# A change to a kernel

A Trainium2 kernel in raw Bass. Each change is traced through the code before it is run; then its result is given, and at the end why.

## The inputs

From the reference program:

~~~python
kernel_name = 'mk_macaron_d2_jaxref_r8_976b86'
~~~

The reference program's inputs, by name, type and shape:

~~~text
L0_attn_x: float32 [2, 1024, 128]
L0_attn_Wi: float32 [256, 128]
L0_attn_bi: float32 [128]
L0_attn_Wf: float32 [256, 128]
L0_attn_bf: float32 [128]
L0_attn_Wg: float32 [256, 128]
L0_attn_bg: float32 [128]
L0_attn_Wo: float32 [256, 128]
L0_attn_bo: float32 [128]
L0_attn_Weg: float32 [128, 128]
L0_attn_beg: float32 [128]
L0_attn_gamma: float32 [128]
L0_attn_beta: float32 [128]
L0_ffn_Wqkv: float32 [6, 128, 3072]
L0_ffn_q_scale: float32 [6, 64]
L0_ffn_k_scale: float32 [6, 64]
L0_ffn_Wo: float32 [6, 1024, 128]
L0_ffn_ln_g: float32 [6, 128]
L0_ffn_ln_b: float32 [6, 128]
L0_ffn_W1: float32 [6, 128, 682]
L0_ffn_b1: float32 [6, 682]
L0_ffn_W2: float32 [6, 341, 128]
L0_ffn_b2: float32 [6, 128]
L1_attn_weight_qkv: float32 [128, 384]
L1_attn_out_w: float32 [128, 128]
L1_attn_out_b: float32 [128]
L1_ffn_wg1: float32 [128, 32]
L1_ffn_bg1: float32 [32]
L1_ffn_wg2: float32 [32, 40]
L1_ffn_bg2: float32 [40]
L1_ffn_We: float32 [20, 128, 128]
L1_ffn_be: float32 [20, 128]
~~~

## The kernel

This version passes the check below. Parts that the changes do not touch are left out, as marked.

~~~python
import itertools
from contextlib import ExitStack
import numpy as np
import concourse.bass as bass
from concourse import mybir
F32 = mybir.dt.float32
F16 = mybir.dt.float16
BF16 = mybir.dt.bfloat16
I32 = mybir.dt.int32
ALU = mybir.AluOpType
ACT = mybir.ActivationFunctionType
AX = mybir.AxisListType
P = 128
B, T = 2, 1024
# ... lines 15 to 23 left out
PAD = WIN + 1
# ... lines 25 to 28 left out
NEWTON, FIRST_OF_NEWTON = 9, 5
# ... lines 30 to 34 left out
    half = np.arange(0, DH, 2, dtype=np.float32)
# ... lines 36 to 54 left out
def rsqrt_steps(dve, done, at, y, v, t, first, part=None):
# ... lines 56 to 75 left out
def rsqrt_of(dve, done, at, total, floor, v, y, t, part):
    rsqrt_steps(dve, done, at, y, v, t,
                lambda: dve.scalar_tensor_tensor(out=v, in0=total, scalar=1e-24, in1=floor, op0=ALU.max, op1=ALU.add), part)
# ... lines 79 to 91 left out
    def sb(name, shape, dt=F32):
        return ctx.enter_context(nc.sbuf_tensor(name, shape, dt))
# ... lines 94 to 96 left out
    def sem(name):
        if not held:
            ctx.callback(give_back)
        held.append(nc.alloc_semaphore(name=name))
        return held[-1]
# ... lines 102 to 105 left out
def load_phase(nc, c, d, s, first):
    with ExitStack() as ctx:
        sb, ps, sem = scope(nc, ctx)
# ... lines 109 to 116 left out
        c.col = {name: DEPTH * LV + i for i, name in enumerate(single)}
        with nc.Block() as block:
# ... lines 119 to 142 left out
            def _(act):
# ... lines 144 to 160 left out
                act.copy(c.cols[:, :], turned_rows[:, :]).then_inc(copied, 1)
# ... lines 162 to 171 left out
def norm_phase(nc, c, name, src, dst, affine=None, beside=None):
    NGR = B * NG
    with ExitStack() as ctx:
        sb, ps, sem = scope(nc, ctx)
# ... lines 176 to 183 left out
        tok_ready, stat, aggr, var_ready, newton = sem(name + "tok_ready"), sem(name + "stat"), sem(name + "aggr"), sem(name + "var_ready"), sem(name + "newton")
        xn_ready, back_ready, out_done = sem(name + "xn_ready"), sem(name + "back_ready"), sem(name + "out_done")
        place = [(g // NG, PAD + (g % NG) * GT) for g in range(NGR)]
        with nc.Block() as block:
# ... lines 188 to 220 left out
            def _(act):
                for g, (b, s) in enumerate(place):
                    act.wait_ge(back_ready, g + 1)
                    if affine:
                        gain, offset = (c.cols[:, c.col[x]:c.col[x] + 1] for x in affine)
                        act.activation(dst[:, b, s:s + GT], back[g][:, :], ACT.Identity, bias=offset, scale=gain).then_inc(out_done, 1)
                    else:
                        act.copy(dst[:, b, s:s + GT], back[g][:, :]).then_inc(out_done, 1)
def residual_phase(nc, c, name, scale):
    with ExitStack() as ctx:
        _, _, sem = scope(nc, ctx)
        done = sem(name)
        with nc.Block() as block:
            @block.vector
            def _(dve):
                for b in range(B):
                    dve.scalar_tensor_tensor(out=c.X[:, b, PAD:PAD + T], in0=c.xA[:, b, PAD:PAD + T], scalar=scale, in1=c.X[:, b, PAD:PAD + T],
                                             op0=ALU.mult, op1=ALU.add).then_inc(done, 1)
# ... lines 239 to 241 left out
PAIRS_IN = TILES // 2
SPAN = 4
STAGES = TILES // (2 * SPAN)
GROUP = 2
GCOLS = GROUP * P
LAST = PAIRS_IN + 5
LATER = 2
RING = NW + 1
STEPS_AN_ITERATION = 21
FIRST_ITERATION, FIRST_SLOT = 24, 29
AHEAD = 32
# ... lines 253 to 259 stand in the diff
def pair_place(g):
    stage, layer, _, t = place(2 * g)
# ... lines 262 to 268 left out
def feeds_recurrence(g):
    return ends_pass(g) and g < PAIRS_IN // 2
def from_recurrence(g):
    return pair_ok(g) and g >= PAIRS_IN // 2 and pair_place(g)[1] == 0
def counted(of, limit):
    return list(itertools.accumulate(of(n) for n in range(limit)))
# ... lines 275 to 279 left out
FED = counted(feeds_recurrence, PAIRS_IN)
TAKEN = counted(from_recurrence, PAIRS_IN)
# ... lines 282 to 291 left out
def newton_runs(n):
    return NEWTON * (n if n < TILES else TILES + (n - TILES) // 2)
# ... lines 294 to 298 left out
    last = (t + 1) * P - 1 + FIRST_SLOT
# ... lines 300 to 304 left out
def prepares(f):
    return [t for t in range(NT) if prepared_at(t) == f]
# ... lines 307 to 320 left out
class MainSemaphores:
    def __init__(self, new):
        def sem(name):
            return new("m_" + name)
# ... lines 325 to 336 left out
        self.q_ssq, self.k_ssq, self.newton = sem("q_ssq"), sem("k_ssq"), sem("newton")
# ... lines 338 to 346 left out
        self.fx_ready, self.f_rows, self.f_taken, self.f_stat, self.f_aggr = sem("fx_ready"), sem("f_rows"), sem("f_taken"), sem("f_stat"), sem("f_aggr")
        self.table_loaded, self.f_xn, self.f_flipped = sem("table_loaded"), sem("f_xn"), sem("f_flipped")
        self.f_xnT, self.f_gate, self.f_gelu, self.f_lin = sem("f_xnT"), sem("f_gate"), sem("f_gelu"), sem("f_lin")
        self.f_prod, self.f_out, self.f_x = sem("f_prod"), sem("f_out"), sem("f_x")
# ... lines 351 to 360 stand in the diff
        self.tg_ready, self.es_ready, self.ex_ready = sem("tg_ready"), sem("es_ready"), sem("ex_ready")
        self.plus_one, self.gates_ready, self.parts_done, self.c_done, self.rn_done, self.h_ready = (
            sem("plus_one"), sem("gates_ready"), sem("parts_done"), sem("c_done"), sem("rn_done"), sem("h_ready"))
GATES = ("g", "i", "f", "o")
SIGMAS, PARTS, RN = 488, 496, 504
def tensor_program(pe, c, s):
    bank = c.bank
    qk = [bank[:, h * 512:(h + 1) * 512] for h in range(2)]
    vp, of = bank[:, 1024:1536], bank[:, 1536:2048]
    sc = bank[:, 2048:3072]
    ge, sb = bank[:, 3072:3584], bank[:, 3584:4096]
    let_go = {"qk": None, "sc": None, "vp": None, "of": None}
    def claim(name, semaphore, count):
        if let_go[name]:
            pe.wait_ge(*let_go[name])
        let_go[name] = semaphore, count
    def gate_of(k):
        j, r = divmod(k, AHEAD)
        return INPUTS + j % 2 * 4 * AHEAD + 4 * r
    def sigmoids_of(k):
        j, r = divmod(k, AHEAD)
        return INPUTS + j % 2 * 6 * AHEAD + 6 * r
    def ones(count, part, first=None):
# ... lines 384 to 388 left out
    def recur(k):
# ... lines 390 to 394 left out
        at, to = gate_of(k), sigmoids_of(k)
# ... lines 396 to 401 left out
        pe.wait_ge(s.ge_filled, filled)
# ... lines 403 to 405 left out
        pe.wait_ge(s.sb_filled, filled)
        for gate in range(3):
            cols = slice(to + gate * B, to + (gate + 1) * B)
# ... lines 409 to 419 left out
    def project_q(n, h, part=None):
# ... lines 421 to 431 left out
    def project_k(n, h, part=None):
# ... lines 433 to 441 left out
    def turn_q(n, half, part=None):
# ... lines 443 to 451 left out
    def turn_k(n, half, part=None):
# ... lines 453 to 462 left out
    def score(n, half, part=None):
# ... lines 464 to 484 left out
    def values(n, w, part=None):
# ... lines 486 to 502 left out
    def turn_probs(n, pc, part=None):
# ... lines 504 to 513 left out
    def attend(n, pc, part=None):
# ... lines 515 to 532 left out
    def turn_output(n):
# ... lines 534 to 536 left out
        pe.transpose(of[:, P:2 * P], c.at[:, :], c.ident[:, :]).then_inc(s.o_turned, 1)
# ... lines 538 to 563 left out
    def rows(g):
# ... lines 565 to 567 left out
        claim("of", s.f_taken, g + 1)
        for j in range(GROUP):
            last = pe.transpose(of[:, j * P:(j + 1) * P], c.fx[:, j, :], c.ident[:, :])
        last.then_inc(s.f_rows, 1)
        if feeds_recurrence(g - 1):
            t = pair_place(g - 1)[2]
            pe.wait_ge(s.ended, ENDED[g - 1])
            for j in range(GROUP):
                at = PAD + t * P
                last = pe.transpose(of[:, GCOLS + j * P:GCOLS + (j + 1) * P], c.X[:, j, at:at + P], c.ident[:, :])
            last.then_inc(s.a_rows, 1)
    def back(g):
# ... lines 580 to 582 left out
        if feeds_recurrence(g - 1):
            pe.wait_ge(s.a_xn, 2 * FED[g - 1])
            claim("of", s.a_ready, FED[g - 1])
        else:
            claim("of", s.f_xnT, g + 1)
        for j in range(GROUP):
            last = pe.transpose(of[:, j * P:(j + 1) * P], c.fxn[:, j, :], c.ident[:, :])
        last.then_inc(s.f_flipped, 1)
        if feeds_recurrence(g - 1):
# ... lines 592 to 608 stand in the diff
            return
        t = pair_place(g)[2]
        at = PAD + t * P
        pe.wait_ge(s.y_added, t + 1)
        claim("vp", s.y_taken, TAKEN[g])
        for j in range(GROUP):
            last = pe.transpose(vp[:, j * P:(j + 1) * P], c.xA[:, j, at:at + P], c.ident[:, :])
        last.then_inc(s.y_rows, 1)
    def y_back(f):
        g = f + 2
        if not from_recurrence(g):
            return
        pe.wait_ge(s.y_xn, 2 * TAKEN[g])
        claim("vp", s.y_ready, TAKEN[g])
        for j in range(GROUP):
            last = pe.transpose(vp[:, j * P:(j + 1) * P], c.yxn[:, j, :], c.ident[:, :])
        last.then_inc(s.y_flipped, 1)
    def b_rows(f):
        g = f + 2
        if not from_recurrence(g):
            return
        at = PAD + pair_place(g)[2] * P
        pe.wait_ge(s.y_in_x, TAKEN[g])
        claim("vp", s.b_taken, TAKEN[g])
        for j in range(GROUP):
            last = pe.transpose(vp[:, j * P:(j + 1) * P], c.X[:, j, at:at + P], c.ident[:, :])
        last.then_inc(s.b_rows, 1)
    def b_back(f):
        g = f + 2
        if not from_recurrence(g):
            return
        pe.wait_ge(s.b_xn, 2 * TAKEN[g])
        claim("vp", s.b_ready, TAKEN[g])
        for j in range(GROUP):
            last = pe.transpose(vp[:, j * P:(j + 1) * P], c.bxn[:, j, :], c.ident[:, :])
        last.then_inc(s.b_flipped, 1)
# ... lines 645 to 656 left out
    def lins(g):
# ... lines 658 to 663 left out
        for i, (at, w) in enumerate(FFC):
            out = (of[0:w, 0:GCOLS], of[0:w, GCOLS:], vp[0:w, 0:GCOLS])[i]
            last = pe.matmul(out, c.W1[stage % 2][:, at:at + w], c.fxnT[:, :], start=True, stop=True)
        last.then_inc(s.f_lin, 1)
    def contract(g, part=None):
# ... lines 669 to 671 left out
        if part != 1:
            pe.wait_ge(s.f_prod, 3 * g + 3)
            claim("of", s.f_x, g + 1)
        for i in range(3)[ones(3, part, 1)]:
            w = FFC[i][1]
            last = pe.matmul(of[:, GCOLS:], c.W2[stage % 2][0:w, i, :], c.fg[0:w, i, :], start=(i == 0), stop=(i == 2))
# ... lines 678 to 682 left out
    for f in range(LAST):
        i = 2 * f
        if not steps_run(f):
# ... lines 686 to 692 left out
            turn_output(i - 5)
# ... lines 694 to 700 stand in the diff
            turn_k(i - 3, 0)
            turn_k(i - 3, 1)
            values(i - 4, 3)
            y_rows(f - 1)
            score(i - 3, 0)
# ... lines 706 to 711 stand in the diff
            values(i - 3, 0)
            attend(i - 4, 1)
            values(i - 3, 1)
            y_back(f - 1)
# ... lines 716 to 730 stand in the diff
            project_q(i, 1)
# ... lines 732 to 759 left out
        turn_q(i - 3, 1, 0)
# ... lines 761 to 772 stand in the diff
        values(i - 4, 2, 1)
# ... lines 774 to 782 left out
        y_rows(f - 1)
# ... lines 784 to 788 left out
        project_q(i - 1, 1, 0)
# ... lines 790 to 795 stand in the diff
        step_e()
# ... lines 797 to 809 left out
        y_back(f - 1)
# ... lines 811 to 817 stand in the diff
        values(i - 3, 2, 1)
        turn_q(i - 2, 0)
# ... lines 820 to 825 stand in the diff
        turn_q(i - 2, 1, 0)
# ... lines 827 to 833 stand in the diff
        step_e()
# ... lines 835 to 846 left out
def vector_program(dve, c, s):
    bank = c.bank
    qk, vp, of, sc = bank[:, 0:1024], bank[:, 1024:1536], bank[:, 1536:2048], bank[:, 2048:3072]
# ... lines 850 to 854 left out
        return a.rearrange("p (h a d) -> p h a d", a=2, d=DH // 2)[:, :, ::-1, :]
# ... lines 856 to 862 stand in the diff
        if k < 0:
# ... lines 864 to 870 left out
        if i == 0 and t >= 2:
            dve.wait_ge(s.y_added, t - 1)
# ... lines 873 to 880 left out
        dve.tensor_reduce(c.z[:, 1, :, :].rearrange("p a b -> p (a b)"), parts.rearrange("p (q m) -> p m q", q=2), AX.X, ALU.add).then_inc(s.c_done, 1)
# ... lines 882 to 886 left out
        j = (k + 2) // AHEAD
        if (k + 2) % AHEAD == 0 and j < CHUNKS:
# ... lines 889 to 892 left out
        part = slice(i * INNER, (i + 1) * INNER)
# ... lines 894 to 923 left out
    def squares_q(n):
# ... lines 925 to 930 left out
        if n:
            dve.wait_ge(s.newton, newton_runs(n - 1) + 1)
        dve.tensor_reduce(c.ssq[:, 0:HEADS], heads(sq[:, 0:INNER])[:, :, 0:left_of(n)], AX.X, ALU.add).then_inc(s.q_ssq, 1)
    def squares_k(n):
# ... lines 935 to 940 left out
        if n:
            dve.wait_ge(s.newton, newton_runs(n - 1) + 1)
        dve.tensor_reduce(c.ssq[:, HEADS:2 * HEADS], heads(sq[:, INNER:])[:, :, 0:left_of(n)], AX.X, ALU.add).then_inc(s.k_ssq, 1)
    def norms(n, part):
        g = n // 2 - LATER
# ... lines 946 to 950 left out
        if part == 0 and n % 2 == 0 and pair_ok(g):
# ... lines 952 to 957 stand in the diff
        if not beside_steps(n):
            rsqrt_of(dve, s.newton, newton_runs(n), c.ssq[:, :], c.floor[:, :], c.nv[:, :], c.rnorm[:, :], c.ntmp[:, :], part)
        elif part == 0:
            dve.scalar_tensor_tensor(out=c.nv[:, :], in0=c.ssq[:, :], scalar=1e-24, in1=c.floor[:, :], op0=ALU.max, op1=ALU.add).then_inc(s.newton, 1)
            dve.wait_ge(s.newton, newton_runs(n) + 1)
            dve.tensor_scalar(c.rnorm[:, :].bitcast(I32), c.nv[:, :].bitcast(I32), -0.5, RSQRT_SEED, ALU.mult, ALU.add).then_inc(s.newton, 1)
# ... lines 964 to 980 left out
    def row_sums(n):
# ... lines 982 to 986 left out
        dve.tensor_reduce(c.rsum[n % 2][:, :].rearrange("p (q h) -> p q h", h=4),
                          c.probs[n % 2][:, :, :, :, :].rearrange("p q a h j -> p q h a j"), AX.XY, ALU.add).then_inc(s.summed, 1)
# ... lines 989 to 995 left out
    def residual(n):
# ... lines 997 to 1000 left out
        at, to = PAD + t * P, PAD + t % SPAN * P
# ... lines 1002 to 1006 left out
        dve.tensor_tensor(c.xB[:, b, to:to + P], of[:, P:2 * P], c.xA[:, b, at:at + P], ALU.add).then_inc(s.x_done, 1)
    def aggregates(to, x, stat, aggr, stats, past):
        for j in range(GROUP):
            dve.bn_stats(stats[:, j, :], x[:, j * P:(j + 1) * P]).then_inc(stat, 1)
        for j in range(GROUP):
            dve.wait_ge(stat, past + j + 1)
            dve.bn_aggr(to[:, 2 * j:2 * j + 2], stats[:, j, :]).then_inc(aggr, 1)
# ... lines 1014 to 1026 stand in the diff
                              ALU.subtract, ALU.mult).then_inc(done, 1)
    def normalise(g):
        if not pair_ok(g):
            return
        dve.wait_ge(s.newton, newton_runs(2 * (g + LATER)) + NEWTON)
        if g:
            dve.wait_ge(s.f_flipped, g)
        scaled(c.fxn, c.frow[:, 0:GCOLS], c.ssq[:, FFN_STATS:], c.rnorm[:, FFN_STATS:], s.f_xn)
        if feeds_recurrence(g - 1):
            if FED[g - 1] > 1:
                dve.wait_ge(s.a_flipped, FED[g - 1] - 1)
            scaled(c.axn, c.frow[:, GCOLS:], c.ssq[:, ROW_STATS:], c.rnorm[:, ROW_STATS:], s.a_xn)
    def y_statistics(f):
        g = f + 2
        if not from_recurrence(g):
# ... lines 1042 to 1091 stand in the diff
        layer = pair_place(g)[1]
        dve.wait_ge(s.f_lin, g + 1)
        for i in (2, 0, 1):
            w = FFC[i][1]
            lin = (of[0:w, 0:GCOLS], of[0:w, GCOLS:], vp[0:w, 0:GCOLS])[i]
            k = layer * LV + 3 + i
            dve.scalar_tensor_tensor(out=c.fg[0:w, i, :], in0=lin, scalar=c.cols[0:w, k:k + 1], in1=c.fg[0:w, i, :],
                                     op0=ALU.add, op1=ALU.mult).then_inc(s.f_prod, 1)
    def finish(g):
# ... lines 1101 to 1110 left out
        dve.scalar_tensor_tensor(out=c.xA[:, :, at:at + P], in0=of[:, GCOLS:].rearrange("p (b k) -> p b k", b=B), scalar=c.cols[:, k:k + 1],
                                 in1=c.xB[:, :, of_b:of_b + P], op0=ALU.add, op1=ALU.add).then_inc(s.f_x, 1)
        if ends_pass(g):
            dve.wait_ge(s.f_x, g + 1)
            dve.scalar_tensor_tensor(out=c.X[:, :, at:at + P], in0=c.xA[:, :, at:at + P], scalar=0.5, in1=c.X[:, :, at:at + P],
                                     op0=ALU.mult, op1=ALU.add).then_inc(s.ended, 1)
    step = Steps(recur)
    for f in range(LAST):
        i = 2 * f
        if not steps_run(f):
# ... lines 1121 to 1124 left out
            rotate_q(i - 2, 1)
            row_sums(i - 4)
# ... lines 1127 to 1132 stand in the diff
            y_statistics(f - 1)
# ... lines 1134 to 1159 stand in the diff
            largest(i - 2)
            continue
# ... lines 1162 to 1172 left out
        step()
        row_sums(i - 4)
# ... lines 1175 to 1180 stand in the diff
        rotate_k(i - 2, 1)
        step()
        statistics(f - 3)
        y_statistics(f - 1)
        squares_k(i - 2)
# ... lines 1186 to 1198 stand in the diff
        y_normalise(f - 1)
        centre(i - 3, 1)
# ... lines 1201 to 1219 stand in the diff
        step()
        multiply(f - 3)
        step()
        largest(i - 2)
def scalar_program(act, c, s):
    bank = c.bank
    qk, vp, of, sc = bank[:, 0:1024], bank[:, 1024:1536], bank[:, 1536:2048], bank[:, 2048:3072]
    ge, sb = bank[:, 3072:3584], bank[:, 3584:4096]
# ... lines 1228 to 1234 stand in the diff
        if k < 0:
            return
        at = INPUTS + k // AHEAD % 2 * 4 * AHEAD + 4 * (k % AHEAD)
        act.wait_ge(s.g_done, k + 1)
        act.activation(c.z[:, 0, 0, :], ge[:, at:at + B], ACT.Tanh).then_inc(s.tg_ready, 1)
    def recur(k):
# ... lines 1241 to 1243 left out
        j, r = divmod(k, AHEAD)
        at, to = INPUTS + j % 2 * 4 * AHEAD + 4 * r, INPUTS + j % 2 * 6 * AHEAD + 6 * r
        act.wait_ge(s.s_done, k + 1)
        act.activation(c.es[:, :], sb[:, to:to + 3 * B], ACT.Exp, scale=-1.0).then_inc(s.es_ready, 1)
        act.wait_ge(s.es_ready, k + 1)
        act.activation(c.sums[:, :], c.es[:, :], ACT.Copy, bias=1.0).then_inc(s.plus_one, 1)
# ... lines 1250 to 1253 left out
        if (k + 2) % AHEAD == 0 and j + 1 < CHUNKS:
# ... lines 1255 to 1300 left out
    def take_values(n, w):
# ... lines 1302 to 1309 left out
        act.copy(c.Vw[b][:, (NW * t + w) % RING, :], vp).then_inc(s.v_ready, 1)
    def take_probs(n, pc):
# ... lines 1312 to 1316 left out
        act.copy(c.PT[:, pc, :], vp).then_inc(s.pt_ready, 1)
    def take_output(n):
# ... lines 1319 to 1323 left out
        act.copy(c.at[:, :], of[:, 0:P]).then_inc(s.o_ready, 1)
    def take_weights(stage, half):
# ... lines 1326 to 1328 left out
        act.copy(c.WvT[:, half * HALF:(half + 1) * HALF, :], vp.rearrange("p (k m) -> p k m", m=P)).then_inc(s.wv_ready, 1)
    def keep_weights(stage, hq):
# ... lines 1331 to 1334 left out
        act.copy(c.Wvo[stage % 2][:, hq, :], vp).then_inc(s.wvo_ready, 1)
# ... lines 1336 to 1343 left out
    def scale(g):
# ... lines 1345 to 1348 left out
        if feeds_recurrence(g - 1):
            act.wait_ge(s.a_flipped, FED[g - 1])
# ... lines 1351 to 1353 left out
        act.activation(c.fxnT[:, :], of[:, 0:GCOLS], ACT.Identity, bias=c.cols[:, k + 1:k + 2], scale=c.cols[:, k:k + 1]).then_inc(s.f_xnT, 1)
        if feeds_recurrence(g - 1):
            t = pair_place(g - 1)[2]
            at = PAD + t * P
# ... lines 1358 to 1383 stand in the diff
    def take_y_back(i):
        g = i + 2
        if not from_recurrence(g):
            return
        past = TAKEN[g] - 1
        gain, offset = (c.cols[:, c.col[a]:c.col[a] + 1] for a in ("L0_attn_gamma", "L0_attn_beta"))
        act.wait_ge(s.y_flipped, past + 1)
        if past:
            act.wait_ge(s.y_in_x, past)
        act.activation(c.yl[:, :], vp[:, 0:GCOLS], ACT.Identity, bias=offset, scale=gain).then_inc(s.y_ready, 1)
    def take_b_rows(i):
        g = i + 2
        if not from_recurrence(g):
            return
        past = TAKEN[g] - 1
        act.wait_ge(s.b_rows, past + 1)
        if past:
            act.wait_ge(s.b_xn, 2 * past)
        act.copy(c.brow[:, :], vp[:, 0:GCOLS]).then_inc(s.b_taken, 1)
    def take_y_rows(i):
        g = i + 2
        if not from_recurrence(g):
            return
        past = TAKEN[g] - 1
        act.wait_ge(s.y_rows, past + 1)
        if past:
            act.wait_ge(s.y_xn, 2 * past)
        act.copy(c.yrow[:, :], vp[:, 0:GCOLS]).then_inc(s.y_taken, 1)
    def take_b_back(i):
        g = i + 2
        if not from_recurrence(g):
            return
        at = PAD + pair_place(g)[2] * P
        act.wait_ge(s.b_flipped, TAKEN[g])
        act.copy(c.xA[:, :, at:at + P], vp[:, 0:GCOLS].rearrange("p (b k) -> p b k", b=B)).then_inc(s.b_ready, 1)
    def gelu(g):
# ... lines 1420 to 1425 left out
        for i in (2, 0, 1):
            w = FFC[i][1]
            gate = (of[0:w, 0:GCOLS], of[0:w, GCOLS:], vp[0:w, 0:GCOLS])[i]
            k = layer * LV + 6 + i
            act.activation(c.fg[0:w, i, :], gate, ACT.Gelu, bias=c.cols[0:w, k:k + 1]).then_inc(s.f_gelu, 1)
        act.activation(c.scrap[:, :], c.ones[:, 0:1], ACT.Exp).then_inc(s.table_loaded, 1)
    beg = c.cols[:, c.col["L0_attn_beg"]:c.col["L0_attn_beg"] + 1]
    for vg in c.vg:
        for b in range(B):
            act.activation(vg[:, :].rearrange("p (k c) -> p c k", k=P)[:, B + b, :], c.ones[:, :], ACT.Identity, bias=beg, scale=0.0).then_inc(s.offset_in, 1)
    act.wait_ge(s.offset_in, 2 * B)
    step_g, step = Steps(recur_g), Steps(recur)
    for f in range(LAST):
        i = 2 * f
        if not steps_run(f):
# ... lines 1441 to 1448 left out
            evacuate(f - 1)
            keep_made(f - 1, 0)
# ... lines 1451 to 1477 stand in the diff
            square_q(i)
            continue
# ... lines 1480 to 1493 left out
        take_output(i - 5)
        exponent(i - 4)
# ... lines 1496 to 1505 stand in the diff
        square_k(i - 2)
        step_g()
# ... lines 1508 to 1514 stand in the diff
        take_y_rows(f - 1)
        take_k(i - 3, 1)
# ... lines 1517 to 1525 stand in the diff
        step_g()
        step()
# ... lines 1528 to 1531 left out
        take_values(i - 3, 1)
        step_g()
# ... lines 1534 to 1540 stand in the diff
        take_values(i - 3, 2)
        step_g()
# ... lines 1543 to 1554 stand in the diff
        gelu(f - 3)
# ... lines 1556 to 1561 left out
def pool_program(pool, c, s):
# ... lines 1563 to 1565 left out
    def shift(n):
# ... lines 1567 to 1573 left out
        if from_recurrence(g):
            pool.wait_ge(s.b_ready, TAKEN[g])
# ... lines 1576 to 1606 left out
    def add_q(n):
# ... lines 1608 to 1611 left out
        pool.tensor_tensor(t1, t1, t2[:, :], ALU.add).then_inc(s.q_sum, 1)
    def add_k(n):
# ... lines 1614 to 1617 left out
        pool.tensor_tensor(t1, t1, t2[:, :], ALU.add).then_inc(s.k_sum, 1)
    def norm_q(n):
        if not tile_ok(n):
            return
        pool.wait_ge(s.newton, NEWTON * (n + 1))
# ... lines 1623 to 1626 left out
    def norm_k(n):
        if not tile_ok(n):
            return
        pool.wait_ge(s.newton, NEWTON * (n + 1))
# ... lines 1631 to 1634 left out
    def fold_q(n):
        if not tile_ok(n) or not beside_steps(n):
            return
        x, past = heads(c.sq[:, 0:INNER]), FOLDS * (FOLDED[n] - 1)
        pool.wait_ge(s.q_sq, n + 1)
        for i in range(FOLDS):
# ... lines 1641 to 1643 left out
            pool.tensor_tensor(x[:, :, 0:w], x[:, :, 0:w], x[:, :, w:2 * w], ALU.add).then_inc(s.q_folded, 1)
    def fold_k(n):
        if not tile_ok(n) or not beside_steps(n):
            return
        x, past = heads(c.sq[:, INNER:]), FOLDS * (FOLDED[n] - 1)
        pool.wait_ge(s.k_sq, n + 1)
        for i in range(FOLDS):
# ... lines 1651 to 1653 left out
            pool.tensor_tensor(x[:, :, 0:w], x[:, :, 0:w], x[:, :, w:2 * w], ALU.add).then_inc(s.k_folded, 1)
    def root(n):
# ... lines 1656 to 1659 left out
        past = ROOT_STEPS * (FOLDED[n] - 1)
        pool.wait_ge(s.newton, newton_runs(n) + 2)
# ... lines 1662 to 1665 left out
        pool.tensor_scalar(u, t, scale * scale, scale * linear, ALU.mult, ALU.add).then_inc(s.root_step, 1)
# ... lines 1667 to 1669 left out
        pool.tensor_scalar(u, u, constant, None, ALU.add).then_inc(s.root_step, 1)
# ... lines 1671 to 1677 left out
        pool.tensor_scalar(t, t, -0.5, 1.5, ALU.mult, ALU.add).then_inc(s.root_step, 1)
        pool.wait_ge(s.root_step, past + 9)
        pool.tensor_tensor(y, t, y, ALU.mult).then_inc(s.newton, NEWTON - 2)
# ... lines 1681 to 1687 left out
    def shift_rows(g):
# ... lines 1689 to 1692 left out
        if g:
            pool.wait_ge(s.f_rows, g)
# ... lines 1695 to 1708 left out
    def add_h(f):
        for t in range(NT):
            if added_at(t) == f:
                at = PAD + t * P
                pool.wait_ge(s.h_ready, P * (t + 1))
                pool.tensor_tensor(c.xA[:, :, at:at + P], c.h[t % 2][:, :, :], c.xA[:, :, at:at + P], ALU.add).then_inc(s.y_added, 1)
    def add_y(f):
# ... lines 1716 to 1719 left out
        pool.wait_ge(s.y_ready, TAKEN[g])
        pool.tensor_tensor(c.X[:, :, at:at + P], c.X[:, :, at:at + P], c.yl[:, :].rearrange("p (b k) -> p b k", b=B), ALU.add).then_inc(s.y_in_x, 1)
    pool.memset(c.ssq[:, :], 1.0).then_inc(s.cleared, 1)
    pool.memset(c.floor[:, 0:2 * HEADS], 0.0).then_inc(s.cleared, 1)
    pool.memset(c.floor[:, 2 * HEADS:], 1e-5).then_inc(s.cleared, 1)
# ... lines 1725 to 1883 left out
        sb, ps, sem = scope(nc, ctx)
# ... lines 1885 to 1924 left out
def main_phase(nc, c, s):
    with ExitStack() as ctx:
        sb, ps, sem = scope(nc, ctx)
# ... lines 1928 to 1930 left out
        c.vg, c.vs = ([sb(f"{x}{i}", [P, n * P]) for i in range(2)] for x, n in (("vg", 2 * B), ("vs", 3 * B)))
# ... lines 1932 to 1934 left out
        c.ssq, c.floor, c.nv, c.rnorm, c.ntmp = (sb(x, [P, STATS]) for x in ("ssq", "floor", "nv", "rnorm", "ntmp"))
        c.mx, c.nu = sb("mx", [P, HEADS]), sb("nu", [P, STATS])
# ... lines 1937 to 1941 left out
        c.fx, c.fxnT = sb("fx", [P, GROUP, P]), sb("fxnT", [P, GCOLS])
# ... lines 1943 to 1949 stand in the diff
        c.h = [sb(f"h{i}", [P, B, P]) for i in range(2)]
        c.z = sb("z", [P, 2, 2, B])
        c.es, c.sums, c.oc = sb("es", [P, 3 * B]), sb("sums", [P, 3 * B]), sb("oc", [P, B])
        c.bank = ps("banks", [P, 8 * 512])
# ... lines 1954 to 1970 left out
def experts_phase(nc, c, nm):
    E, N16 = EXPERTS, B * NT
    EP = E + 8 - TOPK
    with ExitStack() as ctx:
        sb, ps, sem = scope(nc, ctx)
# ... lines 1976 to 1985 left out
        with ExitStack() as low:
# ... lines 1987 to 1992 left out
            with nc.Block() as block:
# ... lines 1994 to 2026 left out
                def _(act):
                    for g in range(4):
                        act.wait_ge(h_done, g + 1)
                        act.activation(hT[:, g // 2, (g % 2) * GT:(g % 2 + 1) * GT], h_ps[g][0:GH, :], ACT.Gelu, bias=bg1[:, :]).then_inc(gelu, 1)
# ... lines 2031 to 2064 left out
        with ExitStack() as low:
# ... lines 2066 to 2071 left out
            with nc.Block() as block:
# ... lines 2073 to 2106 left out
                def _(dve):
                    def add(b, t, n):
                        dve.wait_ge(turned, n + 1)
                        at = PAD + t * P
                        dve.scalar_tensor_tensor(out=c.X[:, b, bass.ds(at, P)], in0=o_ps[:, 0:P], scalar=0.5,
                                                 in1=c.X[:, b, bass.ds(at, P)], op0=ALU.mult, op1=ALU.add).then_inc(added, 1)
                    def body(b, t, n, before):
                        dve.tensor_copy(gates_now[b][:, :], gates[:, bass.ds(b * NT + t, 1), 0:E].rearrange("p n e -> p (n e)")).then_inc(gates_taken, 1)
                        dve.wait_ge(gates_taken, n + 1)
                        for e in range(E):
# ... lines 2117 to 2120 left out
                            gate, z, acc = gates_now[b][:, e:e + 1], z_ps[:, e * P:(e + 1) * P], y[b][e % 2][:, :]
                            if e < 2:
                                dve.tensor_scalar(acc, z, gate, None, ALU.mult).then_inc(y_done, 1)
                            else:
                                dve.wait_ge(y_done, n * E + e - 1 + E)
                                dve.scalar_tensor_tensor(out=acc, in0=z, scalar=gate, in1=acc, op0=ALU.mult, op1=ALU.add).then_inc(y_done, 1)
                    tiles(dve, body, add)
def full_attention_phase(nc, c):
    BAND = P // 4
    with ExitStack() as ctx:
        sb, ps, sem = scope(nc, ctx)
# ... lines 2132 to 2140 left out
        bank = ps("a_banks", [P, 8 * 512])
        part = lambda i, n=1: bank[:, i * 512:(i + n) * 512]
        w_in, rounded, made, evacuated, turned_w = sem("fa_w_in"), sem("fa_rounded"), sem("fa_made"), sem("fa_evacuated"), sem("fa_turned_w")
        with nc.Block() as block:
# ... lines 2145 to 2160 left out
            def _(pe):
# ... lines 2162 to 2166 left out
                for n in range(B * NT):
                    if n % 4 == 0:
                        pe.wait_ge(evacuated, n // 4 + 1)
# ... lines 2170 to 2174 left out
                pe.wait_ge(evacuated, 8)
                pe.transpose(part(4)[:, 0:P], ow[:, :], c.ident[:, :]).then_inc(turned_w, 1)
            @block.scalar
            def _(act):
                for what in range(2):
                    for g in range(4):
                        act.wait_ge(made, 4 * what + g + 1)
                        act.activation((qT, kT)[what][:, g // 2, (g % 2) * GT:(g % 2 + 1) * GT], part(4 * what + g), ACT.Copy,
                                       scale=(float(P) ** -0.5, 1.0)[what]).then_inc(evacuated, 1)
                for g in range(4):
                    act.wait_ge(made, 8 + g + 1)
                    act.copy(V[:, 4 * g:4 * g + 4, :].rearrange("p n d -> p (n d)"), part(g)).then_inc(evacuated, 1)
                act.wait_ge(turned_w, 1)
                act.copy(owT[:, :], part(4)[:, 0:P]).then_inc(evacuated, 1)
        q_taken, scored, maxed, negated, exped = sem("fa_q_taken"), sem("fa_scored"), sem("fa_maxed"), sem("fa_negated"), sem("fa_exped")
        inverted, normed, p_turned, pt_ready = sem("fa_inverted"), sem("fa_normed"), sem("fa_p_turned"), sem("fa_pt_ready")
        y_done, y_ready, o_done, added = sem("fa_y_done"), sem("fa_y_ready"), sem("fa_o_done"), sem("fa_added")
        start_at_one(nc, [scored, exped, pt_ready, y_ready, added, p_turned, y_done])
        s_ps, t_ps, y_ps, o_ps = [part(0, 2), part(2, 2)], part(4, 2), part(6), part(7)
        with nc.Block() as block:
# ... lines 2195 to 2210 left out
            def _(pe):
# ... lines 2212 to 2225 left out
                def attend(b, t, n):
                    pe.wait_ge(pt_ready, n + 1 + 1)
                    pe.wait_ge(y_ready, n + 1)
# ... lines 2229 to 2247 left out
            def _(dve):
# ... lines 2249 to 2258 left out
                def add(b, t, n):
                    dve.wait_ge(o_done, n + 1)
                    at = t * P + PAD
                    bias = c.cols[:, c.col["L1_attn_out_b"]:c.col["L1_attn_out_b"] + 1]
# ... lines 2263 to 2300 left out
        sb, ps, sem = scope(nc, ctx)
# ... lines 2302 to 2329 left out
        sb, ps, sem = scope(nc, ctx)
# ... lines 2331 to 2338 left out
        c.cols = sb("cols", [P, P])
# ... lines 2340 to 2384 left out
~~~

## The check

Each version is built for the chip and then run in the instruction-level simulator with its race detector on. The run must end, and the outputs must be finite and agree with the reference within bounds. A version can fail by a data race, a semaphore race, a deadlock, NaN or inf, wrong values, a read of memory that it has not written, or a refusal by the build. The simulator fills memory that was never written with NaN and refuses most reads of bytes that still belong to an earlier tile.

## Change 1, to the kernel above

~~~diff
--- before.py
+++ after.py
@@ -253,7 +253,8 @@
 INPUTS = 96
 CHUNKS = T // AHEAD
 FFN_STATS, ROW_STATS = 2 * HEADS, 2 * HEADS + 2 * GROUP
-STATS = ROW_STATS + 2 * GROUP
+Y_STATS = ROW_STATS + 2 * GROUP
+STATS = Y_STATS + 2 * GROUP
 def place(n):
     stage = n // (2 * SPAN)
     return stage, stage % DEPTH, n % 2, SPAN * (stage // DEPTH % 2) + n // 2 % SPAN
@@ -351,10 +352,11 @@
         self.ended, self.a_rows, self.a_stat, self.a_aggr, self.a_xn, self.a_flipped, self.a_ready = (
             sem("ended"), sem("a_rows"), sem("a_stat"), sem("a_aggr"), sem("a_xn"), sem("a_flipped"), sem("a_ready"))
         self.projected, self.evacuated = sem("projected"), sem("evacuated")
-        self.y_added, self.y_rows, self.y_taken, self.y_stat, self.y_aggr, self.y_newton, self.y_xn, self.y_flipped, self.y_ready, self.y_in_x = (
-            sem("y_added"), sem("y_rows"), sem("y_taken"), sem("y_stat"), sem("y_aggr"), sem("y_newton"), sem("y_xn"), sem("y_flipped"), sem("y_ready"), sem("y_in_x"))
-        self.b_rows, self.b_taken, self.b_stat, self.b_aggr, self.b_newton, self.b_xn, self.b_flipped, self.b_ready = (
-            sem("b_rows"), sem("b_taken"), sem("b_stat"), sem("b_aggr"), sem("b_newton"), sem("b_xn"), sem("b_flipped"), sem("b_ready"))
+        self.inner_projected, self.inner_evacuated = sem("inner_projected"), sem("inner_evacuated")
+        self.y_added, self.y_rows, self.y_taken, self.y_stat, self.y_aggr, self.y_xn, self.y_flipped, self.y_ready, self.y_in_x = (
+            sem("y_added"), sem("y_rows"), sem("y_taken"), sem("y_stat"), sem("y_aggr"), sem("y_xn"), sem("y_flipped"), sem("y_ready"), sem("y_in_x"))
+        self.b_rows, self.b_taken, self.b_stat, self.b_aggr, self.b_xn, self.b_flipped, self.b_ready = (
+            sem("b_rows"), sem("b_taken"), sem("b_stat"), sem("b_aggr"), sem("b_xn"), sem("b_flipped"), sem("b_ready"))
         self.r_in, self.zeroed, self.opened, self.offset_in = sem("r_in"), sem("zeroed"), sem("opened"), sem("offset_in")
         self.ge_filled, self.sb_filled = sem("ge_filled"), sem("sb_filled")
         self.g_done, self.s_done, self.e_done = sem("g_done"), sem("s_done"), sem("e_done")
@@ -592,17 +594,16 @@
             for j in range(GROUP):
                 last = pe.transpose(of[:, GCOLS + j * P:GCOLS + (j + 1) * P], c.axn[:, j, :], c.ident[:, :])
             last.then_inc(s.a_flipped, 1)
-    def project(f):
+    def project(f, half):
         for t in prepares(f):
             at = PAD + t * P
             pe.wait_ge(s.r_in, 16 * 9)
             pe.wait_ge(s.a_ready, t + 1)
-            claim("of", s.evacuated, 4 * (t + 1))
-            claim("vp", s.evacuated, 4 * (t + 1))
-            for gate in range(4):
-                out = (of, vp)[gate // 2][:, gate % 2 * GCOLS:(gate % 2 + 1) * GCOLS]
+            claim(("of", "vp")[half], (s.inner_evacuated, s.evacuated)[half], 2 * (t + 1))
+            for gate in (2 * half, 2 * half + 1):
+                out = (of, vp)[half][:, gate % 2 * GCOLS:(gate % 2 + 1) * GCOLS]
                 last = pe.matmul(out, c.Wg[:, gate, 0, :], c.xA[:, :, at:at + P], start=True, stop=True)
-            last.then_inc(s.projected, 1)
+            last.then_inc((s.inner_projected, s.projected)[half], 1)
     def y_rows(f):
         g = f + 2
         if not from_recurrence(g):
@@ -694,7 +695,8 @@
             turn_q(i - 3, 1)
             project_k(i - 2, 0)
             make_weights(f - 1, 0)
-            project(f - 1)
+            project(f - 1, 0)
+            project(f - 1, 1)
             project_k(i - 2, 1)
             values(i - 4, 2)
             rows(f - 3)
@@ -706,6 +708,7 @@
             turn_probs(i - 4, 0)
             project_q(i - 1, 0)
             project_q(i - 1, 1)
+            b_back(f - 2)
             attend(i - 4, 0)
             turn_probs(i - 4, 1)
             score(i - 3, 1)
@@ -716,15 +719,14 @@
             project_k(i - 1, 0)
             project_k(i - 1, 1)
             turn_output(i - 4)
-            b_rows(f - 1)
             values(i - 3, 2)
             turn_q(i - 2, 0)
             back(f - 3)
+            b_rows(f - 1)
             values(i - 3, 3)
             turn_k(i - 2, 0)
             make_weights(f - 1, 1)
             turn_q(i - 2, 1)
-            b_back(f - 1)
             gates(f - 3)
             project_q(i, 0)
             score(i - 2, 0)
@@ -761,12 +763,13 @@
         step_e()
         turn_q(i - 3, 1, 1)
         project_k(i - 2, 0)
+        project(f - 1, 1)
         step()
         project_k(i - 2, 1, 0)
         step_e()
         project_k(i - 2, 1, 1)
         make_weights(f - 1, 0)
-        project(f - 1)
+        project(f - 1, 0)
         step()
         values(i - 4, 2, 0)
         step_e()
@@ -790,6 +793,7 @@
         step()
         project_q(i - 1, 1, 1)
         step_e()
+        b_back(f - 2)
         attend(i - 4, 0)
         step()
         turn_probs(i - 4, 1)
@@ -811,7 +815,6 @@
         project_k(i - 1, 0, 1)
         project_k(i - 1, 1)
         turn_output(i - 4)
-        b_rows(f - 1)
         step()
         values(i - 3, 2, 0)
         step_e()
@@ -820,6 +823,7 @@
         step()
         back(f - 3)
         step_e()
+        b_rows(f - 1)
         values(i - 3, 3)
         turn_k(i - 2, 0)
         step()
@@ -827,7 +831,6 @@
         step_e()
         turn_q(i - 2, 1, 1)
         make_weights(f - 1, 1)
-        b_back(f - 1)
         gates(f - 3)
         step()
         project_q(i, 0, 0)
@@ -856,7 +859,8 @@
     def fill(j):
         t, part = divmod(j, P // AHEAD)
         dve.wait_ge(s.opened, 1)
-        dve.wait_ge(s.evacuated, 4 * (t + 1))
+        dve.wait_ge(s.evacuated, 2 * (t + 1))
+        dve.wait_ge(s.inner_evacuated, 2 * (t + 1))
         dve.tensor_copy(d[:, INPUTS + j % 2 * 6 * AHEAD:INPUTS + (j % 2 + 1) * 6 * AHEAD],
                         c.vs[t % 2][:, part * 6 * AHEAD:(part + 1) * 6 * AHEAD]).then_inc(s.sb_filled, 1)
     def recur(k):
@@ -952,6 +956,8 @@
             dve.wait_ge(s.f_aggr, 2 * (g + 1))
             if feeds_recurrence(g - 1):
                 dve.wait_ge(s.a_aggr, 2 * FED[g - 1])
+        if part == 0 and from_recurrence(n // 2 + LATER):
+            dve.wait_ge((s.y_aggr, s.b_aggr)[n % 2], 2 * TAKEN[n // 2 + LATER])
         if part == 0 and n:
             dve.wait_ge(s.q_scaled, min(n, TILES))
             dve.wait_ge(s.k_scaled, min(n, TILES))
@@ -1014,13 +1020,14 @@
     def statistics(g):
         if not pair_ok(g):
             return
-        dve.wait_ge(s.f_taken, g + 1)
+        dve.wait_ge(s.f_rows, g + 1)
         if g:
             dve.wait_ge(s.f_xn, 2 * g)
-        aggregates(c.ssq[:, FFN_STATS:], c.frow[:, 0:GCOLS], s.f_stat, s.f_aggr, c.fstat, 2 * g)
+        aggregates(c.ssq[:, FFN_STATS:], of[:, 0:GCOLS], s.f_stat, s.f_aggr, c.fstat, 2 * g)
         if feeds_recurrence(g - 1):
             past = FED[g - 1] - 1
-            aggregates(c.ssq[:, ROW_STATS:], c.frow[:, GCOLS:], s.a_stat, s.a_aggr, c.astat, 2 * past)
+            dve.wait_ge(s.a_rows, past + 1)
+            aggregates(c.ssq[:, ROW_STATS:], of[:, GCOLS:], s.a_stat, s.a_aggr, c.astat, 2 * past)
     def scaled(to, x, mean, rstd, done):
         for j in range(GROUP):
             dve.tensor_scalar(to[:, j, :], x[:, j * P:(j + 1) * P], mean[:, 2 * j:2 * j + 1], rstd[:, 2 * j + 1:2 * j + 2],
@@ -1042,50 +1049,46 @@
             return
         past = TAKEN[g] - 1
         dve.wait_ge(s.y_taken, past + 1)
-        aggregates(c.ysq, c.yrow[:, :], s.y_stat, s.y_aggr, c.ystat, 2 * past)
-    def y_root(f, part):
-        g = f + 2
-        if not from_recurrence(g):
-            return
-        past = TAKEN[g] - 1
-        if part == 0:
-            dve.wait_ge(s.y_aggr, 2 * past + 2)
-        rsqrt_of(dve, s.y_newton, NEWTON * past, c.ysq[:, :], c.floor[:, FFN_STATS:FFN_STATS + 2 * GROUP],
-                 c.gv[:, :], c.gr[:, :], c.gt[:, :], part)
+        if past:
+            dve.wait_ge(s.b_xn, 2 * past)
+        aggregates(c.ssq[:, Y_STATS:], c.yrow[:, :], s.y_stat, s.y_aggr, c.ystat, 2 * past)
     def y_normalise(f):
         g = f + 2
         if not from_recurrence(g):
             return
         past = TAKEN[g] - 1
-        dve.wait_ge(s.y_newton, NEWTON * (past + 1))
+        dve.wait_ge(s.newton, newton_runs(2 * f) + NEWTON)
         if past:
             dve.wait_ge(s.y_flipped, past)
-        scaled(c.yxn, c.yrow[:, :], c.ysq, c.gr, s.y_xn)
+        scaled(c.yxn, c.yrow[:, :], c.ssq[:, Y_STATS:], c.rnorm[:, Y_STATS:], s.y_xn)
     def b_statistics(f):
         g = f + 2
         if not from_recurrence(g):
             return
         past = TAKEN[g] - 1
         dve.wait_ge(s.b_taken, past + 1)
-        aggregates(c.ysq, c.brow[:, :], s.b_stat, s.b_aggr, c.bstat, 2 * past)
-    def b_root(f, part):
-        g = f + 2
-        if not from_recurrence(g):
-            return
-        past = TAKEN[g] - 1
-        if part == 0:
-            dve.wait_ge(s.b_aggr, 2 * past + 2)
-        rsqrt_of(dve, s.b_newton, NEWTON * past, c.ysq[:, :], c.floor[:, FFN_STATS:FFN_STATS + 2 * GROUP],
-                 c.gv[:, :], c.gr[:, :], c.gt[:, :], part)
+        dve.wait_ge(s.y_xn, 2 * (past + 1))
+        aggregates(c.ssq[:, Y_STATS:], c.brow[:, :], s.b_stat, s.b_aggr, c.bstat, 2 * past)
     def b_normalise(f):
         g = f + 2
         if not from_recurrence(g):
             return
         past = TAKEN[g] - 1
-        dve.wait_ge(s.b_newton, NEWTON * (past + 1))
+        dve.wait_ge(s.newton, newton_runs(2 * f + 1) + NEWTON)
         if past:
             dve.wait_ge(s.b_flipped, past)
-        scaled(c.bxn, c.brow[:, :], c.ysq, c.gr, s.b_xn)
+        scaled(c.bxn, c.brow[:, :], c.ssq[:, Y_STATS:], c.rnorm[:, Y_STATS:], s.b_xn)
+    def evacuate(f):
+        for t in prepares(f):
+            vg, vs = (a[t % 2][:, :].rearrange("p (k c) -> p c k", k=P) for a in (c.vg, c.vs))
+            dve.wait_ge(s.inner_projected, t + 1)
+            if t >= 2:
+                dve.wait_ge(s.sb_filled, P // AHEAD * (t - 1))
+                dve.wait_ge(s.ge_filled, P // AHEAD * (t - 1))
+            for gate in range(2):
+                k = c.col["L0_attn_b" + GATES[gate]]
+                dve.tensor_scalar(vs[:, 0:B, :] if gate else vg[:, 0:B, :], of[:, gate * GCOLS:(gate + 1) * GCOLS].rearrange("p (b k) -> p b k", b=B),
+                                  c.cols[:, k:k + 1], None, ALU.add).then_inc(s.inner_evacuated, 1)
     def multiply(g):
         if not pair_ok(g):
             return
@@ -1127,6 +1130,8 @@
             invert(i - 4)
             residual(i - 5)
             squares_q(i - 2)
+            evacuate(f - 1)
+            b_normalise(f - 2)
             rotate_k(i - 2, 0)
             rotate_k(i - 2, 1)
             statistics(f - 3)
@@ -1134,26 +1139,21 @@
             squares_k(i - 2)
             norms(i - 2, 0)
             norms(i - 2, 1)
-            y_root(f - 1, 0)
             rotate_q(i - 1, 0)
             rotate_q(i - 1, 1)
-            y_root(f - 1, 1)
             largest(i - 3)
             centre(i - 3, 0)
             y_normalise(f - 1)
             centre(i - 3, 1)
             squares_q(i - 1)
             normalise(f - 3)
-            b_statistics(f - 1)
             residual(i - 4)
             rotate_k(i - 1, 0)
-            b_root(f - 1, 0)
-            b_root(f - 1, 1)
-            b_normalise(f - 1)
             rotate_k(i - 1, 1)
             row_sums(i - 3)
             invert(i - 3)
             squares_k(i - 1)
+            b_statistics(f - 1)
             norms(i - 1, 0)
             norms(i - 1, 1)
             multiply(f - 3)
@@ -1175,6 +1175,8 @@
         invert(i - 4)
         step()
         squares_q(i - 2)
+        evacuate(f - 1)
+        b_normalise(f - 2)
         step()
         rotate_k(i - 2, 0)
         step()
@@ -1186,13 +1188,11 @@
         step()
         norms(i - 2, 0)
         norms(i - 2, 1)
-        y_root(f - 1, 0)
         step()
         rotate_q(i - 1, 0)
         step()
         rotate_q(i - 1, 1)
         step()
-        y_root(f - 1, 1)
         largest(i - 3)
         step()
         centre(i - 3, 0)
@@ -1201,19 +1201,16 @@
         step()
         squares_q(i - 1)
         normalise(f - 3)
-        b_statistics(f - 1)
         step()
         residual(i - 4)
         rotate_k(i - 1, 0)
         step()
-        b_root(f - 1, 0)
-        b_root(f - 1, 1)
-        b_normalise(f - 1)
         rotate_k(i - 1, 1)
         step()
         row_sums(i - 3)
         invert(i - 3)
         squares_k(i - 1)
+        b_statistics(f - 1)
         step()
         norms(i - 1, 0)
         norms(i - 1, 1)
@@ -1228,7 +1225,7 @@
     def fill(j):
         t, part = divmod(j, P // AHEAD)
         act.wait_ge(s.opened, 1)
-        act.wait_ge(s.evacuated, 4 * (t + 1))
+        act.wait_ge(s.inner_evacuated, 2 * (t + 1))
         act.copy(ge[:, INPUTS + j % 2 * 4 * AHEAD:INPUTS + (j % 2 + 1) * 4 * AHEAD],
                  c.vg[t % 2][:, part * 4 * AHEAD:(part + 1) * 4 * AHEAD]).then_inc(s.ge_filled, 1)
     def recur_g(k):
@@ -1358,26 +1355,26 @@
             act.copy(c.xA[:, :, at:at + P], of[:, GCOLS:].rearrange("p (b k) -> p b k", b=B)).then_inc(s.a_ready, 1)
     def evacuate(f):
         for t in prepares(f):
-            vg, vs = (a[t % 2][:, :].rearrange("p (k c) -> p c k", k=P) for a in (c.vg, c.vs))
+            vs = c.vs[t % 2][:, :].rearrange("p (k c) -> p c k", k=P)
             act.wait_ge(s.projected, t + 1)
             if t >= 2:
                 act.wait_ge(s.sb_filled, P // AHEAD * (t - 1))
-                act.wait_ge(s.ge_filled, P // AHEAD * (t - 1))
-            for gate in range(4):
+            for gate in (2, 3):
                 k = c.col["L0_attn_b" + GATES[gate]]
-                to = vs[:, (gate - 1) * B:gate * B, :] if gate else vg[:, 0:B, :]
-                x = (of, vp)[gate // 2][:, gate % 2 * GCOLS:(gate % 2 + 1) * GCOLS]
-                act.activation(to, x.rearrange("p (b k) -> p b k", b=B), ACT.Identity, bias=c.cols[:, k:k + 1]).then_inc(s.evacuated, 1)
+                act.activation(vs[:, (gate - 1) * B:gate * B, :], vp[:, gate % 2 * GCOLS:(gate % 2 + 1) * GCOLS].rearrange("p (b k) -> p b k", b=B),
+                               ACT.Identity, bias=c.cols[:, k:k + 1]).then_inc(s.evacuated, 1)
     def take_rows(g):
         if not pair_ok(g):
             return
         act.wait_ge(s.f_rows, g + 1)
+        act.wait_ge(s.f_stat, 2 * (g + 1))
         cols = GCOLS
         if g:
             act.wait_ge(s.f_xn, 2 * g)
         if feeds_recurrence(g - 1):
             cols = 2 * GCOLS
             act.wait_ge(s.a_rows, FED[g - 1])
+            act.wait_ge(s.a_stat, 2 * FED[g - 1])
         elif feeds_recurrence(g - 2):
             act.wait_ge(s.a_xn, 2 * FED[g - 2])
         act.copy(c.frow[:, 0:cols], of[:, 0:cols]).then_inc(s.f_taken, 1)
@@ -1451,27 +1448,27 @@
             square_k(i - 2)
             take_values(i - 4, 2)
             take_k(i - 3, 0)
-            take_rows(f - 3)
             take_values(i - 4, 3)
             take_y_rows(f - 1)
             take_k(i - 3, 1)
             take_probs(i - 4, 0)
+            take_rows(f - 3)
             square_q(i - 1)
+            take_b_back(f - 2)
             take_probs(i - 4, 1)
             take_values(i - 3, 0)
             take_output(i - 4)
             take_values(i - 3, 1)
             take_y_back(f - 1)
             exponent(i - 3)
-            take_b_rows(f - 1)
             square_k(i - 1)
             take_values(i - 3, 2)
             take_q(i - 2, 0)
             scale(f - 3)
+            take_b_rows(f - 1)
             take_values(i - 3, 3)
             take_k(i - 2, 0)
             keep_made(f - 1, 1)
-            take_b_back(f - 1)
             take_q(i - 2, 1)
             gelu(f - 3)
             take_k(i - 2, 1)
@@ -1496,10 +1493,10 @@
         step_g()
         step()
         take_values(i - 4, 1)
+        evacuate(f - 1)
         step_g()
         take_q(i - 3, 1)
         step()
-        evacuate(f - 1)
         step_g()
         keep_made(f - 1, 0)
         step()
@@ -1508,7 +1505,6 @@
         step()
         take_values(i - 4, 2)
         take_k(i - 3, 0)
-        take_rows(f - 3)
         step_g()
         take_values(i - 4, 3)
         step()
@@ -1517,9 +1513,11 @@
         step_g()
         step()
         take_probs(i - 4, 0)
+        take_rows(f - 3)
         step_g()
         step()
         square_q(i - 1)
+        take_b_back(f - 2)
         step_g()
         step()
         take_probs(i - 4, 1)
@@ -1534,7 +1532,6 @@
         step()
         take_y_back(f - 1)
         exponent(i - 3)
-        take_b_rows(f - 1)
         step_g()
         step()
         square_k(i - 1)
@@ -1543,12 +1540,12 @@
         step()
         take_q(i - 2, 0)
         scale(f - 3)
+        take_b_rows(f - 1)
         step_g()
         take_values(i - 3, 3)
         step()
         take_k(i - 2, 0)
         keep_made(f - 1, 1)
-        take_b_back(f - 1)
         take_q(i - 2, 1)
         step_g()
         step()
@@ -1943,7 +1940,6 @@
         c.fxn, c.axn, c.yxn, c.bxn = (sb(x, [P, GROUP, P]) for x in ("fxn", "axn", "yxn", "bxn"))
         c.yl, c.yrow, c.brow = (sb(x, [P, GCOLS]) for x in ("yl", "yrow", "brow"))
         c.frow = sb("frow", [P, 2 * GCOLS])
-        c.ysq, c.gv, c.gr, c.gt = (sb(x, [P, 2 * GROUP]) for x in ("ysq", "gv", "gr", "gt"))
         c.fg = sb("fg", [P, 3, GCOLS])
         c.fstat, c.astat, c.ystat, c.bstat = (sb(x, [P, GROUP, 6]) for x in ("fstat", "astat", "ystat", "bstat"))
         c.Weg = sb("Weg", [P, P])
~~~

### Trace

1. Hunks in order.
- Constants: `Y_STATS` takes the old end of the statistics columns and `STATS` grows by 4.
- Semaphores: `inner_projected` and `inner_evacuated` are new. `y_newton` and `b_newton` go.
- PE `project(f, half)`: half 0 writes `of` (gates 0, 1), half 1 writes `vp` (gates 2, 3), with counts of 2 per t.
- PE order: `b_back` becomes `b_back(f - 2)` before `attend(i - 4, 0)`, and `b_rows` comes after `back`.
- DVE `fill` waits on two counters. `norms` waits on `y_aggr`/`b_aggr`.
- DVE `statistics` reads PSUM `of` instead of SBUF `frow`.
- DVE `y_root`/`b_root` go, and both normalisations use `ssq`/`rnorm`. A DVE `evacuate` is new.
- ACT: `fill` waits on `inner_evacuated`, `evacuate` keeps gates 2 and 3, `take_rows` waits on `f_stat`/`a_stat`, and several calls move.
- Allocation: `ysq, gv, gr, gt` go.

2. Widths. `c.ssq, c.floor, c.nv, c.rnorm, c.ntmp` and `c.nu` are all `[P, STATS]`. Initial bytes come from `pool.memset(c.ssq[:, :], 1.0)` and `pool.memset(c.floor[:, 2 * HEADS:], 1e-5)`, which reach the four new columns. A mean column gives `max(mean, 1e-24) + 1e-5`, which is positive. No NaN arises there. Space: four small tiles go and six grow by 16 bytes, so growth is negligible.

3. Is the merged root the right one? In iteration f, `y_statistics(f - 1)` has g = f+1. `norms(i - 2, 0)` has n = 2f-2, so n//2 + LATER = f+1 and n%2 = 0: it waits for `y_aggr` at 2*TAKEN[f+1]. `y_normalise(f - 1)` waits `newton_runs(2f-2) + NEWTON`, the same run. `norms(i - 1)` has n = 2f-1 and waits `b_aggr` for the same g. One iteration later `b_normalise` gets f-1 and waits `newton_runs(2f-1) + 9`. For n >= TILES the runs halve, but g < PAIRS_IN means f-1 <= PAIRS_IN-3 and n <= TILES-5. With the Pool root the count is 2 + (NEWTON - 2) = 9. The indices agree.

4. Are the shared columns overwritten early? `b_statistics` waits `y_xn` at 2*(past + 1), so the y means have been consumed. The next `y_statistics` waits `b_xn` at 2*past; `b_normalise(f - 2)` stands earlier in the same iteration and supplies it. `b_normalise(f - 2)` also precedes `norms(i - 2)`, whose DVE seed write is what lets the Pool root proceed; the Vector queue is strict FIFO. Closed by `dve.wait_ge(s.b_xn, 2 * past)` for the `ssq` columns and, against the Pool root's write of `rnorm`, by that order with its wait for `newton`.

5. Moved `b_back`. PE order around it is `turn_probs(i - 4, 0)`, `b_back(f - 2)`, `turn_probs(i - 4, 1)`. ACT has `take_probs(i - 4, 0)`, `take_b_back(f - 2)`, `take_probs(i - 4, 1)`. The `vp` claims are drained in the order made. `b_rows` after `back` uses `vp`; ACT has `take_b_rows` after `scale` and before `take_values(i - 3, 3)`, matching PE.

6. Split projection. Counts: t = 0 gives `evacuated` 2 and `inner_evacuated` 2; t = 7 gives 16 each. DVE `fill` waits for both, because gate 1 (into `vs`) is the DVE's. ACT `fill` needs only `vg`, written on DVE alone. With t >= 2 both writers wait `sb_filled` at 4*(t-1), and the DVE also waits `ge_filled`. DVE writes `vs[:, 0:B]` and ACT writes `vs[:, B:3B]`: disjoint. The operands are fp32 PSUM into SBUF with one PSUM tensor each, legal on DVE.

7. Could the split deadlock? PE does `project(f - 1, 1)` after `project_k(i - 2, 0)`, while ACT does `evacuate` before `take_q(i - 3, 1)`. One cycle would be `project_k` claiming what `take_q` releases. The bodies of `project_k` and `turn_q` are left out. The exact step counts before DVE `evacuate` are partly left out too. No cycle is shown in printed lines.

8. `take_rows` now waits for DVE `f_stat`. On DVE, `statistics(f - 3)` follows `evacuate(f - 1)` and `rotate_k(i - 2, 1)`. PE issues `project` and `project_k` before `rows(f - 3)`. On ACT, `take_rows` moved after `take_probs(i - 4, 0)`, beyond `square_k` and `take_k`. PE's next printed `of` user is `attend(i - 4, 0)`, after `turn_probs(i - 4, 0)`, so `of` is not needed sooner. `f_taken` now implies that DVE reads are done, so the claim covers both readers.

9. Is the DVE read of `of` ordered against the PE writes of that bank? `of` is `bank[:, 1536:2048]`: 512 fp32, exactly one 2 KiB bank. In `rows(g)` PE transposes into `of[:, 0:256]` and does `last.then_inc(s.f_rows, 1)`. If `feeds_recurrence(g - 1)`, it then waits `pe.wait_ge(s.ended, ENDED[g - 1])` and transposes into `of[:, GCOLS + j * P:...]`, finally incrementing `a_rows`.

DVE does `dve.wait_ge(s.f_rows, g + 1)`, then `bn_stats` on `of[:, 0:GCOLS]` for two tiles. Only after those aggregates does it do `dve.wait_ge(s.a_rows, past + 1)`. So after `f_rows`, the DVE may read columns 0..255 while PE writes columns 256..511 of the same bank on the same 128 partitions.

10. Might `ended` order them? `ended` comes from DVE `finish(g - 1)`. If that stood after `statistics(g)`, the wait for `a_rows` inside `statistics` could never be met: PE waits `ended`, DVE waits `a_rows`. So `finish(g - 1)` must be issued before `statistics(g)`, and its increment says nothing about the later `bn_stats`. The PE transposes wait on no `f_stat`. Neither direction is ordered.

11. Does this trip occur? `feeds_recurrence` is true for `ends_pass(g)` with g < PAIRS_IN//2, the trips that fill `FED` and release `a_ready` for t = 0 to 7. Take the first, FED = 1: PE sets `f_rows` to g+1 and goes on to the two other transposes. The DVE has only `f_rows` as its gate.

Before the change ACT waited for both `f_rows` and `a_rows` before its copy, and DVE read SBUF `frow`. `scale` likewise waits `a_flipped` before touching `of[:, 0:GCOLS]`. The Trainium skill's PSUM page says that a TensorE write and a VectorE read on one bank and quadrant collide even at disjoint columns, and that guards must be by bank. The bytes are disjoint, so the values in a simple model stay right; the fault is the bank conflict.

12. Is real overlap certain? Often not: the DVE reaches `statistics` after both `rotate_k` calls and could find PE already past its second pair. An ordering-based detector would report it, while one that looks only at overlapping times might not.

13. Weighing. The root merge, column reuse and split counters close on printed waits. A deadlock through left-out claims or step placement is possible but unsupported. The fault met first is the unordered `bn_stats` read of `of[:, 0:GCOLS]` beside the `a_rows` transposes in that bank. The forecast is a bank conflict reported as a data race, with real doubt over whether the schedule or the detector exposes it.

Verdict before the run: it fails with a data race (chance of passing: 42 in 100).

### Result

The version failed with a data race.

~~~text
PsumBankConflict: PSUM bank conflict (core 0): DVE READ(banks) and the earlier PE WRITE(banks) both use PSUM bank 3, partitions 0-31, and nothing orders them: the earlier instruction is PE instruction #5708 and engine DVE is only synchronized with PE instructions through #5706.
Prior Instruction I-16763 :  PE Matmult out=[dt.float32@banks_set+1920:[[4096, 128], [1, 128]]] in=[dt.float32@ident_set:[[128, 128], [1, 128]], dt.float32@X_set+1090:[[2114, 128], [1, 128]]] start_tensor_calc=True stop_tensor_calc=True is_transpose=True tile_size=(128, 128) tile_position=(0, 0)  update:S[m_a_rows]++1
Current Instruction I-69247 : DVE BNStats wait:S[m_f_xn]>=42 out=[dt.float32@fstat_set:[[12, 128], [1, 6]]] in=[dt.float32@banks_set+1536:[[4096, 128], [1, 128]]]  update:S[m_f_stat]++1
~~~

## Trying a fix

Step 9 found this fault. PE #5708 increments `m_a_rows`; DVE is synchronized through #5706 only. The reading `BNStats` waits for `m_f_xn` at 42, so g = 21. Waiting for `a_rows` before the first aggregates covers both transpose groups and adds no PE wait.

~~~diff
--- before.py
+++ after.py
@@ -1022,4 +1022,6 @@
             return
         dve.wait_ge(s.f_rows, g + 1)
+        if feeds_recurrence(g - 1):
+            dve.wait_ge(s.a_rows, FED[g - 1])
         if g:
             dve.wait_ge(s.f_xn, 2 * g)
@@ -1027,5 +1029,4 @@
         if feeds_recurrence(g - 1):
             past = FED[g - 1] - 1
-            dve.wait_ge(s.a_rows, past + 1)
             aggregates(c.ssq[:, ROW_STATS:], of[:, GCOLS:], s.a_stat, s.a_aggr, c.astat, 2 * past)
     def scaled(to, x, mean, rstd, done):
~~~

Both reads of `of` now follow the last transpose into its bank, and `take_rows` still waits for both statistics before `f_taken` frees it. The moved wait has the same count, and `a_rows` needs nothing from the skipped `bn_stats`, so no new cycle arises. The main risk is a second fault at later trips: the merged y and b roots and the moved `b_back` may not have run yet when this message came. Chance of passing: 77 in 100.

The patched version failed with a data race.

~~~text
RaceCondition: Single-core race (core 0)
READ(frow) without proper synchronization with prior op WRITE(frow) which is Activation instruction #7894, but this READ is only synchronized with Activation instructions through #7893.
Prior Instruction I-111086 : ACT TensorCopy wait:S[m_f_xn]>=190 out=[dt.float32@frow_set:[[512, 128], [1, 256]]] in=[dt.float32@banks_set+1536:[[4096, 128], [1, 256]]]  update:S[m_f_taken]++1
[cut]
~~~

### A second try, on top of the first

The bank conflict is gone and a fault that it hid shows. ACT #7894 copies 256 columns of `of` into `frow` and increments `m_f_taken`; its wait for `m_f_xn` at 190 gives 2 * g = 190, so g = 95. The cut message names no reader, but the printed one is `scaled` in `normalise(g)`. Change 1 replaced the wait for `f_taken` in `statistics` with one for `f_rows`. That waited for the copy on behalf of `normalise` too, which itself waits only for `newton` and `f_flipped`. Earlier trips likely got the order through later ACT results. The wait belongs in `normalise`, so that `statistics` can still read PSUM ahead of the copy. One copy fills both halves, so count g + 1 covers the `axn` read too. `y_statistics` and `b_statistics` keep their `taken` waits.

~~~diff
--- before.py
+++ after.py
@@ -1038,4 +1038,5 @@
             return
         dve.wait_ge(s.newton, newton_runs(2 * (g + LATER)) + NEWTON)
+        dve.wait_ge(s.f_taken, g + 1)
         if g:
             dve.wait_ge(s.f_flipped, g)
~~~

Every read of `frow` now follows the copy that fills it. ACT issues `take_rows(f - 3)` before `square_q(i - 1)`, and DVE reaches `normalise(f - 3)` after `squares_q(i - 1)`, with `statistics(f - 3)` earlier still, so the added wait closes no cycle. The message comes from g = 95, the last pair by the printed counts, so little of the main phase remains untested. A further hidden race in the drain is the remaining risk. Chance of passing: 89 in 100.

The patched version passed the check.

The run confirms both waits together under the check; the patched version was not run on a chip. The patch cures both faults and gives up only the overlap of the first `bn_stats` pair with the second transposes in feeding trips. The second try's "waits only for `newton` and `f_flipped`" is false: feeding trips after the first also wait for `a_flipped`. Its "the last pair by the printed counts" is a guess: the value of `TILES` is left out. The first try's "no new cycle" rests on where `finish` stands, which is left out; the passing run shows no deadlock.

## Why change 1 failed

The rule that decides the first fault stands on the Trainium skill's PSUM page, and the first message applies it: guards go by bank and quadrant, not by bytes. Before the change these lines were protected because the DVE read `c.frow` after `f_taken`, and ACT's copy out of `of` waited for `a_rows`.

The second fault follows the ordinary rule: a read on one engine needs a wait that covers the write on another. One wait for `f_taken` had served both `statistics` and `normalise`.

On a chip an overlap in the bank would raise `PSUM_COLLISION` and mostly give the reader wrong data. Whether this schedule overlaps there is not run.

The trace in hindsight. Steps 9 and 10 decided the first fault, with the right pair, bank and missing order.

False: step 6, "written on DVE alone": ACT also writes `vg` columns B and B + 1 at the start, under `offset_in`. Step 11, "The DVE has only `f_rows` as its gate": it also waits for `f_xn` at 2 * g, though the DVE raises that itself, so it orders nothing against PE.

Step 8 named `attend(i - 4, 0)` as an `of` user from a left-out body. Its "beyond `square_k`" gives the place of `take_rows`, not the move: the call already stood after `square_k(i - 2)` and `take_k(i - 3, 0)`. Step 7 rested on left-out lines, and step 10 inferred where `finish` stands. The first result settles step 12's doubt: the detector reports missing order.

The trace missed that `normalise` lost its `f_taken` order on `c.frow`. The first try missed it too; its run showed it, and the patched version adds that wait.

To carry over. When a reader moves from an SBUF copy to the PSUM bank itself, order its read, before or after, against every access that another engine makes to that bank in the same quadrants, disjoint columns included. Check also which later reader of the copy relied on the wait that was replaced.
